# A change to a kernel

A Trainium2 kernel in raw Bass. Each change is traced through the code before it is run; then its result is given, and at the end why.

## The inputs

The reference program's inputs, by name, type and shape:

~~~text
x: float32 [64, 64, 128]
ctx_1024: float32 [64, 64, 128]
mask_BxS2_fk1: float32 [64, 64]
mask_BxS2_ik0: int32 [64, 64]
L0_xattn_Wq: float32 [128, 1024]
L0_xattn_Wk: float32 [128, 1024]
L0_xattn_Wv: float32 [128, 1024]
L0_xattn_Wo: float32 [1024, 128]
L0_ffn_rW1: float32 [128, 512]
L0_ffn_rb1: float32 [512]
L0_ffn_rW2: float32 [512, 512]
L0_ffn_rb2: float32 [512]
L0_ffn_rW3: float32 [512, 8]
L0_ffn_rb3: float32 [8]
L0_ffn_eW1: float32 [8, 128, 512]
L0_ffn_eb1: float32 [8, 512]
L0_ffn_eW2: float32 [8, 512, 128]
L0_ffn_eb2: float32 [8, 128]
L1_xattn_q_w: float32 [128, 128]
L1_xattn_q_b: float32 [128]
L1_xattn_k_w: float32 [128, 128]
L1_xattn_k_b: float32 [128]
L1_xattn_v_w: float32 [128, 128]
L1_xattn_v_b: float32 [128]
L1_ffn_kernel: bfloat16 [128, 128]
L1_ffn_input_scale: float32 [1]
L1_ffn_kernel_scale: float32 [1]
L1_ffn_bias: bfloat16 [128]
L2_xattn_Wq: float32 [128, 128]
L2_xattn_bq: float32 [128]
L2_xattn_Wk: float32 [128, 128]
L2_xattn_bk: float32 [128]
L2_xattn_Wv: float32 [128, 128]
L2_xattn_bv: float32 [128]
L2_xattn_Wo: float32 [128, 128]
L2_xattn_bo: float32 [128]
L2_ffn_router_w: float32 [8, 128]
L2_ffn_w1: float32 [8, 512, 128]
L2_ffn_b1: float32 [8, 512]
L2_ffn_w2: float32 [8, 128, 512]
L2_ffn_b2: float32 [8, 128]
L3_xattn_q_w: float32 [128, 128]
L3_xattn_q_b: float32 [128]
L3_xattn_k_w: float32 [128, 128]
L3_xattn_k_b: float32 [128]
L3_xattn_v_w: float32 [128, 128]
L3_xattn_v_b: float32 [128]
L3_xattn_o_w: float32 [128, 128]
L3_xattn_o_b: float32 [128]
L3_ffn_router_w: float32 [8, 128]
L3_ffn_experts_bias: float32 [8]
L3_ffn_w1: float32 [8, 128, 256]
L3_ffn_w3: float32 [8, 128, 256]
L3_ffn_w2: float32 [8, 256, 128]
L3_ffn_sw1: float32 [1, 128, 256]
L3_ffn_sw3: float32 [1, 128, 256]
L3_ffn_sw2: float32 [1, 256, 128]
~~~

## The kernel

This version passes the check below. Parts that the changes do not touch are left out, as marked.

~~~python
from contextlib import ExitStack
import numpy as np
import concourse.bass as bass
from concourse import mybir
F32 = mybir.dt.float32
F32R = mybir.dt.float32r
BF16 = mybir.dt.bfloat16
U32 = mybir.dt.uint32
I32 = mybir.dt.int32
ALU = mybir.AluOpType
ACT = mybir.ActivationFunctionType
AX = mybir.AxisListType.X
P = 128
# ... lines 14 to 16 left out
TILES = TOKENS // P
# ... lines 18 to 20 left out
UNIT = 4
# ... lines 22 to 58 left out
class Step:
    def __init__(self, i, off, stride=2):
        self.i, self.off, self.stride = i, off, stride
    def minus(self, n):
        return Step(self.i, self.off - n, self.stride)
    def at(self, k, c):
        rest = k * self.off + c
        if self.i is None:
            return rest
        by = self.i * (self.stride * k)
        return by + rest if rest >= 0 else by - (-rest)
    def inside(self, n):
        return self.i is not None or 0 <= self.off < n
    def past(self, n):
        return self.i is not None or self.off >= n
    @property
    def parity(self):
        return self.off % 2
def pipelined(eng, n, lag, body, unroll=2):
    first = (lag + unroll - 1) // unroll * unroll
    for s in range(first):
        body(Step(None, s))
    with eng.Fori(first // unroll, n // unroll) as i:
        for off in range(unroll):
            body(Step(i, off, unroll))
    for s in range(n, n + lag):
        body(Step(None, s))
def tile_of(buffer, u, k=1, c=0):
    at = u.at(k, c)
    if isinstance(at, int):
        return buffer[:, at, :]
    return buffer[:, bass.ds(at, 1), :].rearrange("p a c -> p (a c)")
class Core:
    def __init__(self, nc, stack, args):
# ... lines 93 to 96 left out
        self.mean = self.sb("mean", [P, TILES])
        self.rstd = self.sb("rstd", [P, TILES])
# ... lines 99 to 102 left out
    def sb(self, name, shape, dt=F32, stack=None):
        return (stack or self.stack).enter_context(self.nc.sbuf_tensor(name, shape, dt))
    def sem(self, name):
        return self.stack.enter_context(self.nc.semaphore(name))
# ... lines 107 to 113 left out
def token_stats(core, dve, ready, u):
    dve.wait_ge(ready, u.at(1, 1))
    dve.wait_ge(ready, 1)
    core.nc.vector.bn_stats(tile_of(core.stats, u), tile_of(core.x, u))
def add_and_norm(core, dve, added, u, y, base):
    x_u = tile_of(core.x, u)
    core.nc.vector.tensor_tensor(x_u, y, base if base is not None else x_u, ALU.add).then_inc(added, 1)
    token_stats(core, dve, added, u)
def norm_scale(core, dve, nth):
# ... lines 123 to 127 left out
    nc.vector.tensor_tensor(core.mean[:], even, odd, ALU.add)
# ... lines 129 to 131 left out
    nc.vector.tensor_scalar(core.mean[:], core.mean[:], 0.5, None, ALU.mult)
# ... lines 133 to 139 left out
    nc.vector.reciprocal(core.rstd[:], std[:]).then_inc(newton, 1)
    dve.wait_ge(newton, 5 * nth + 1)
    nc.vector.tensor_tensor(half[:], core.rstd[:], core.rstd[:], ALU.mult).then_inc(newton, 1)
# ... lines 143 to 147 left out
    nc.vector.tensor_tensor(core.rstd[:], core.rstd[:], half[:], ALU.mult).then_inc(newton, 1)
# ... lines 149 to 152 left out
def normalize(core, u, out, rstd, sem, k=1, c=0):
    at = u.at(k, c)
    one = slice(at, at + 1) if isinstance(at, int) else bass.ds(at, 1)
    ins = core.nc.vector.tensor_scalar(out, tile_of(core.x, u, k, c), core.mean[:, one], rstd[:, one],
                                       ALU.subtract, ALU.mult)
    if sem is not None:
        ins.then_inc(sem, 1)
def allocate(core, names, stack=None):
    for group in names:
        core.groups[group] = GROUPS[group]
        core.loaded[group] = core.sem("loaded_" + group)
        core.loads[group] = DMA_INC * len(GROUPS[group])
# ... lines 165 to 173 left out
def load_and_first_stats(core, names):
# ... lines 175 to 178 left out
    with nc.Block() as block:
        @block.sync
        def _(sp):
            for q in range(quarters):
                part = slice(q * tiles, (q + 1) * tiles)
# ... lines 184 to 192 left out
def halved_step(s):
    return Step(s.i, s.off // 2, s.stride // 2)
def wide_attention(core, nth, later):
    nc, args, w = core.nc, core.args, core.w
    hd = 64
    scale = hd ** -0.5
    slots = 4
    with ExitStack() as stack:
        sb = lambda name, shape, dt=F32: core.sb("wide_" + name, shape, dt, stack)
        sem = lambda name: core.stage_sem("wide_" + name)
# ... lines 203 to 228 left out
        scored, topped, shifted, exped, masked = sem("scored"), sem("topped"), sem("shifted"), sem("exped"), sem("masked")
        summed, safe, inverted = sem("summed"), sem("safe"), sem("inverted")
        pt_made, pt_taken, headed, normed = sem("pt_made"), sem("pt_taken"), sem("headed"), sem("normed")
        ht_made, ht_taken, made_y, added = sem("ht_made"), sem("ht_taken"), sem("made_y"), sem("added")
        settled = sem("settled")
        s_bank, p_bank, t_bank, o_bank = core.bank[0:2], core.bank[2:4], core.bank[4:6], core.bank[6:8]
        half = lambda n: slice(SEQ * n, SEQ * n + SEQ)
        by_pair = lambda bank: bank[:].rearrange("p (f d) -> p f d", d=hd)
        LAG = 5
        def stages(s):
            return s.minus(1), s.minus(3), s.minus(4), s.minus(5)
        with nc.Block() as block:
            @block.sync
            def _(sp):
                def body(s):
                    if s.off % 2 == 0 and s.inside(TILES):
                        q = halved_step(s)
                        slot = q.off % slots
                        if s.past(8):
                            sp.wait_ge(masked, q.at(4, -12))
                        at = q.at(1, 0)
                        one = lambda k: slice(k * at, k * at + k) if isinstance(at, int) else bass.ds(q.at(k, 0), k)
                        sp.dma_start(ctx[slot][:].rearrange("p (t k) -> p t k", t=2), args["ctx_t"][:, one(2), :]
                                     ).then_inc(landed[slot], DMA_INC)
                        sp.dma_start(mask_row[slot][:], args["mask_f_rows"][one(1), :].to_broadcast([P, 2 * P])
                                     ).then_inc(landed[slot], DMA_INC)
                        sp.dma_start(key_mask[slot][:], args["mask_f_keys"][:, one(2), :]).then_inc(landed[slot], DMA_INC)
# ... lines 256 to 259 left out
            def _(pool):
# ... lines 261 to 265 left out
                def mask_ctx(q):
                    slot = q.off % slots
                    pool.wait_ge(landed[slot], q.minus(slot).at(3 * DMA_INC // slots, 3 * DMA_INC))
                    if q.past(slots):
# ... lines 270 to 290 left out
            def _(dve):
                norm_scale(core, dve, nth)
                arrived(core, dve, "wide")
                nc.vector.tensor_tensor(query_scale[:], core.rstd[:], w["mask_f_col"][:], ALU.mult).then_inc(query_ready, 1)
                dve.wait_ge(query_ready, 1)
                nc.vector.scalar_tensor_tensor(query_shift[:], core.mean[:], -1.0, query_scale[:], ALU.mult, ALU.mult
                                               ).then_inc(query_ready, 1)
                def body(s):
                    p, b, c, d = stages(s)
                    if d.inside(TILES):
                        dve.wait_ge(inverted, d.at(1, 1))
                        dve.wait_ge(headed, d.at(1, 1))
                        if d.past(1):
                            dve.wait_ge(ht_made, d.at(2, 0))
                        for h2 in range(2):
                            nc.vector.tensor_tensor(heads_out[:, :, h2], by_pair(o_bank[h2]),
                                                    inverse[d.parity][:, :, h2].unsqueeze(2).to_broadcast([P, PAIRS, hd]), ALU.mult
                                                    ).then_inc(normed, 1)
# ... lines 309 to 312 left out
                    if b.inside(TILES):
# ... lines 314 to 316 left out
                        if b.past(2):
                            dve.wait_ge(pt_made, b.at(2, -2))
                        for h2 in range(2):
                            dve.wait_ge(topped, b.at(2, 1 + h2))
                            nc.vector.tensor_tensor(probs[b.parity][:, :, h2], by_pair(s_bank[h2]),
                                                    top[:, h2].unsqueeze(2).to_broadcast([P, PAIRS, SEQ]), ALU.subtract
                                                    ).then_inc(shifted, 1)
# ... lines 324 to 331 left out
                    if d.inside(TILES):
                        dve.wait_ge(made_y, d.at(1, 1))
                        add_and_norm(core, dve, added, d, o_bank[0][:, 0:P], None)
# ... lines 335 to 342 left out
            def _(act):
# ... lines 344 to 348 left out
                def body(s):
                    p, b, c, d = stages(s)
                    if s.off % 2 == 0 and s.inside(TILES):
                        for t in range(2):
                            at = s.at(1, t)
                            one = slice(at, at + 1) if isinstance(at, int) else bass.ds(at, 1)
                            ins = nc.scalar.activation(xhat[:, t], tile_of(core.x, s, 1, t), ACT.Identity,
                                                       bias=query_shift[:, one], scale=query_scale[:, one])
# ... lines 357 to 361 left out
                    if c.inside(TILES):
                        for n in range(2):
                            act.wait_ge(v_made, c.at(2, 1 + n))
                            if n == 0 and c.past(1):
# ... lines 366 to 376 left out
                    if b.inside(TILES):
                        for h2 in range(2):
                            act.wait_ge(shifted, b.at(2, 1 + h2))
                            nc.scalar.activation(probs[b.parity][:, :, h2], probs[b.parity][:, :, h2], ACT.Exp, scale=scale
                                                 ).then_inc(exped, 1)
                    if s.off % 2 == 0 and s.inside(TILES):
# ... lines 383 to 386 left out
                        if q.past(1):
# ... lines 388 to 391 left out
            def _(pe):
                arrived(core, pe, "ident", "wide")
                pe.wait_ge(split_low, 2)
                def project(bank, chunks, high, low, rows_high, rows_low, made):
                    for k, f in enumerate(chunks):
                        at, out = slice(f * P, f * P + P), bank[:, k * 2 * P:(k + 1) * 2 * P]
# ... lines 398 to 401 left out
                def body(s):
                    p, b, c, d = stages(s)
                    if b.inside(TILES):
                        pe.wait_ge(q_taken, b.at(2, 4 - 2 * (b.off % 2)))
                        pe.wait_ge(k_taken, b.at(2, 4 - 2 * (b.off % 2)))
                        if b.past(1):
                            pe.wait_ge(shifted, b.at(2, 0))
# ... lines 409 to 417 left out
                    if d.inside(TILES):
                        pe.wait_ge(normed, d.at(2, 2))
# ... lines 420 to 449 left out
                    if p.inside(TILES):
                        q = halved_step(p if p.off % 2 == 0 else p.minus(1))
                        pe.wait_ge(high_taken, q.at(1, 1))
                        pe.wait_ge(low_taken, q.at(1, 1))
                        for n in range(2):
                            if c.inside(TILES):
                                pe.wait_ge(v_taken, c.at(2, 1 + n))
                            elif p.past(1):
# ... lines 458 to 474 left out
                    if c.inside(TILES):
                        pe.wait_ge(pt_taken, c.at(2, 2))
                        pe.wait_ge(v_taken, c.at(2, 2))
                        if d.inside(TILES):
                            pe.wait_ge(added, d.at(1, 1))
# ... lines 480 to 486 left out
                    if s.off % 2 == 0 and s.inside(TILES):
# ... lines 488 to 491 left out
                        elif q.past(1):
# ... lines 493 to 498 left out
def duo_of(buffer, u):
    at = u.at(2, 0)
    span = slice(at, at + 2) if isinstance(at, int) else bass.ds(at, 2)
    return buffer[:, span, :]
def narrow_attention(core, nth, name, over_keys, masked_keys, later=()):
    nc, w, args = core.nc, core.w, core.args
    hd = D // HEADS
    scale = hd ** -0.5
    projects = name != "attn1"
    flat = "p t c -> p (t c)"
    with ExitStack() as stack:
        sb = lambda n, shape, dt=F32: core.sb(f"{name}_{n}", shape, dt, stack)
        sem = lambda n: core.stage_sem(f"{name}_{n}")
        ctx = [sb(f"ctx{n}", [P, 2, P]) for n in range(4)]
        shift = sb("shift", [P, TILES])
# ... lines 514 to 543 left out
        scored, topped, shifted, exped = sem("scored"), sem("topped"), sem("shifted"), sem("exped")
        v_made, v_taken = sem("v_made"), sem("v_taken")
        pt_made, pt_taken, headed = sem("pt_made"), sem("pt_taken"), sem("headed")
        halved, summed, inverted, scaled, normed = sem("halved"), sem("summed"), sem("inverted"), sem("scaled"), sem("normed")
        ht_made, ht_taken, made_y = sem("ht_made"), sem("ht_taken"), sem("made_y")
        based_ready, added = sem("based_ready"), sem("added")
# ... lines 550 to 557 left out
        with nc.Block() as block:
            @block.sync
            def _(sp):
                start_loads(core, sp, later)
                def body(s):
                    if s.inside(DUOS):
                        slot = s.off % 4
                        if s.past(4):
                            sp.wait_ge(v_made, s.at(1, -3))
                        at = s.at(2, 0)
                        part = slice(at, at + 2) if isinstance(at, int) else bass.ds(at, 2)
# ... lines 569 to 571 left out
            def _(pool):
# ... lines 573 to 587 left out
                def body(s):
                    u = s.minus(3)
                    if u.inside(DUOS) and not over_keys:
                        for t in range(2):
                            pool.wait_ge(exped, u.at(2, 1 + t))
                            if u.past(1):
# ... lines 594 to 598 left out
                        if u.past(2):
                            pool.wait_ge(headed, u.at(1, -1))
                        for b in range(2):
                            rows = slice(SEQ * b, SEQ * b + SEQ)
# ... lines 603 to 610 left out
                    u = s.minus(1)
                    if u.inside(DUOS):
                        if masked_keys:
                            if u.past(2):
# ... lines 615 to 617 left out
                        if u.past(1):
# ... lines 619 to 623 left out
                    u = s.minus(3)
                    if u.inside(DUOS):
                        if u.past(2):
                            pool.wait_ge(added, u.at(1, -1))
# ... lines 628 to 632 left out
            def _(dve):
                norm_scale(core, dve, nth)
                nc.vector.scalar_tensor_tensor(shift[:], core.mean[:], -1.0, core.rstd[:], ALU.mult, ALU.mult
# ... lines 636 to 655 left out
                def body(s):
                    f, c, b = s.minus(4), s.minus(3), s.minus(2)
                    if f.inside(DUOS) and over_keys:
# ... lines 659 to 662 left out
                        nc.vector.tensor_tensor(
                            heads[:].rearrange("p t (h d) -> p (t h) d", d=hd), pv[:, :, 0:hd],
                            inverse[:].unsqueeze(2).to_broadcast([P, 2 * HEADS, hd]), ALU.mult).then_inc(normed, 1)
                        if not projects:
                            dve.wait_ge(normed, f.at(1, 1))
                            dve.wait_ge(based_ready, f.at(1, 1))
                            nc.vector.tensor_tensor(duo_of(core.x, f), heads[:], based[f.parity][:], ALU.add).then_inc(added, 1)
# ... lines 670 to 672 left out
                    if c.inside(DUOS) and not over_keys:
# ... lines 674 to 678 left out
                        if c.past(1):
                            dve.wait_ge(scaled, c.at(2, 0))
                        nc.vector.reciprocal(inverse[:], total[:]).then_inc(inverted, 1)
                    if f.inside(DUOS) and projects:
                        dve.wait_ge(made_y, f.at(1, 1))
                        dve.wait_ge(based_ready, f.at(1, 1))
                        nc.vector.tensor_tensor(duo_of(core.x, f).rearrange(flat), y_bank[:, 256:512],
                                                based[f.parity][:].rearrange(flat), ALU.add).then_inc(added, 1)
                        duo_stats(f)
                    if b.inside(DUOS):
                        tops(b, (2, 3))
                        if b.past(2):
# ... lines 691 to 701 left out
                        ins.then_inc(shifted, 1)
                        if not over_keys:
                            dve.wait_ge(v_made, b.at(1, 1))
                            if b.past(2):
# ... lines 706 to 709 left out
                def duo_stats(f):
                    dve.wait_ge(added, f.at(1, 1))
                    for t in range(2):
                        nc.vector.bn_stats(tile_of(core.stats, f, 2, t), tile_of(core.x, f, 2, t))
                pipelined(dve, DUOS, 4, body, 4)
            @block.scalar
            def _(act):
# ... lines 717 to 719 left out
                def body(s):
                    f, c, b, p = s.minus(4), s.minus(3), s.minus(2), s.minus(1)
# ... lines 722 to 731 left out
                    def take_probs(t):
                        for n in range(2):
                            act.wait_ge(pt_made, c.at(4, 2 * t + n + 1))
                            if n == 0 and c.past(1):
# ... lines 736 to 740 left out
                    if p.inside(DUOS):
                        act.wait_ge(projected, p.at(1, 1))
                        if p.past(2):
                            act.wait_ge(scored, p.at(1, -1))
                        nc.scalar.activation(col_t[p.parity][:], p_bank[:, 256:512], ACT.Identity, bias=w[col_b][:, 0:1]
                                             ).then_inc(qk_taken, 1)
                        nc.scalar.activation(row_t[p.parity][:].rearrange(flat), p_bank[:, 0:256], ACT.Identity,
                                             bias=w[row_b][:, 0:1]).then_inc(qk_taken, 1)
                    if s.inside(DUOS):
                        if s.past(2):
                            act.wait_ge(xt_made, s.at(1, -1))
                        for t in range(2):
                            at = s.at(2, t)
                            one = slice(at, at + 1) if isinstance(at, int) else bass.ds(at, 1)
                            ins = nc.scalar.activation(xhat[s.parity][:, t], tile_of(core.x, s, 2, t), ACT.Identity,
                                                       bias=shift[:, one], scale=core.rstd[:, one])
# ... lines 757 to 759 left out
                    if b.inside(DUOS):
                        if over_keys:
                            act.wait_ge(v_made, b.at(1, 1))
                            if b.past(2):
# ... lines 764 to 766 left out
                            for h2 in range(2):
                                rows = slice(SEQ * h2, SEQ * h2 + SEQ)
# ... lines 769 to 772 left out
                        act.wait_ge(shifted, b.at(1, 1))
                        for t in range(2):
                            part = probs[b.parity][:, t].rearrange("p h k -> p (h k)")
                            nc.scalar.activation(part, part, ACT.Exp, scale=scale).then_inc(exped, 1)
                pipelined(act, DUOS, 4, body, 4)
            @block.tensor
            def _(pe):
# ... lines 780 to 785 left out
                half = lambda b: slice(SEQ * b, SEQ * b + SEQ)
                def scores(u):
                    pe.wait_ge(spread, u.at(1, 1))
                    if u.past(1):
                        pe.wait_ge(shifted, u.at(1, 0))
                    if masked_keys:
                        pe.wait_ge(mask_staged, u.at(1, 1))
                    row_tiles = [slice(32 * j, 32 * j + 32) for j in range(4)]
# ... lines 794 to 806 left out
                def heads_back(u):
                    pe.wait_ge(normed, u.at(1, 1))
# ... lines 809 to 811 left out
                def x_back(u):
                    pe.wait_ge(xhat_ready, u.at(1, 1))
                    if u.past(2):
                        pe.wait_ge(v_taken, u.at(1, -1))
                    if u.past(1):
# ... lines 817 to 820 left out
                def probs_back(u, t):
                    pe.wait_ge(exped, u.at(2, 1 + t))
                    for n in range(2):
                        if t == 1:
                            pe.wait_ge(pt_taken, u.at(4, 1 + n))
                        elif u.past(1):
# ... lines 827 to 833 left out
                def outputs(u):
# ... lines 835 to 838 left out
                    else:
                        if u.past(1):
                            pe.wait_ge(added, u.at(1, 0))
# ... lines 842 to 849 left out
                def project(u):
                    pe.wait_ge(xt_taken, u.at(1, 1))
                    pe.wait_ge(ctx_landed[u.off % 4], u.minus(u.off % 4).at(4, DMA_INC))
# ... lines 853 to 856 left out
                def values(u):
                    now = u.minus(-1)
                    if now.inside(DUOS):
                        pe.wait_ge(qk_taken, now.at(2, 2))
                    elif u.past(1):
# ... lines 862 to 874 left out
                def attend(u, t):
                    if t == 0:
                        pe.wait_ge(v_taken, u.at(1, 1))
                        if u.past(1):
                            if projects:
                                pe.wait_ge(added, u.at(1, 0))
                            else:
                                pe.wait_ge(normed, u.at(1, 0))
# ... lines 883 to 892 left out
                def attend_over_queries(u):
                    pe.wait_ge(scaled, u.at(2, 2))
                    if u.past(1):
                        pe.wait_ge(ht_taken, u.at(1, 0))
                    for t in range(2):
                        for g in range(2):
                            for j in range(4):
                                f = 4 * g + j
                                ins = nc.tensor.matmul(
                                    h_bank[32 * j:32 * j + 32, (2 * t + g) * P:(2 * t + g + 1) * P],
                                    v_bd[u.parity][:, t, f].rearrange("p b h d -> p (b h d)"),
                                    probs[u.parity][:, t, 2 * f:2 * f + 2].rearrange("p h l -> p (h l)"), start=True, stop=True)
                    ins.then_inc(headed, 1)
                def body(s):
                    f, c, b, p = s.minus(4), s.minus(3), s.minus(2), s.minus(1)
                    if b.inside(DUOS):
                        scores(b)
                    if f.inside(DUOS) and over_keys and projects:
                        heads_back(f)
                    if p.inside(DUOS):
                        x_back(p)
                    if c.inside(DUOS) and over_keys:
                        probs_back(c, 0)
                    if f.inside(DUOS) and projects:
                        outputs(f)
                    if p.inside(DUOS):
                        project(p)
                    if c.inside(DUOS):
                        if over_keys:
                            attend(c, 0)
                            probs_back(c, 1)
                        else:
                            attend_over_queries(c)
                    if b.inside(DUOS):
                        values(b)
                    if c.inside(DUOS) and over_keys:
                        attend(c, 1)
                pipelined(pe, DUOS, 4, body, 4)
def prepare_mask(core):
    nc, w = core.nc, core.w
    with nc.Block() as block:
        @block.vector
        def _(dve):
            arrived(core, dve, "mask_i")
            nc.vector.tensor_copy(w["batch_rows_bf"][:], w["batch_rows"][:])
            nc.vector.tensor_scalar(w["minus_huge"][:], w["mask_i_rows"][:], 0.0, MASKED, ALU.is_gt, ALU.mult)
def unit_of(buffer, u):
    at = u.at(UNIT, 0)
    span = slice(at, at + UNIT) if isinstance(at, int) else bass.ds(at, UNIT)
    return buffer[:, span, :].rearrange("p a c -> p (a c)")
def units(eng, body):
    with eng.Fori(0, UNITS) as i:
        body(Step(i, 0, 1))
def units_but_last(eng, body):
    body(Step(None, 0), True)
    with eng.Fori(1, UNITS - 1) as i:
        body(Step(i, 0, 1), True)
    body(Step(None, UNITS - 1), False)
def quantize(core, eng, done, count, value, parts, out):
    nc = core.nc
    power, rounded = parts
    nc.vector.tensor_scalar(power.bitcast(U32), value.bitcast(U32), 0x7F800000, None, ALU.bitwise_and).then_inc(done, 1)
    eng.wait_ge(done, count(1))
    nc.vector.tensor_scalar(power, power, 2.0 ** -6, 1.5 * 2.0 ** 20, ALU.max, ALU.mult).then_inc(done, 1)
    eng.wait_ge(done, count(2))
    nc.vector.tensor_tensor(rounded, value, power, ALU.add).then_inc(done, 1)
    eng.wait_ge(done, count(3))
    nc.vector.tensor_tensor(rounded, rounded, power, ALU.subtract).then_inc(done, 1)
    eng.wait_ge(done, count(4))
    nc.vector.tensor_scalar(power, rounded, 2.0 ** 64 / 470 * 2.0 ** 64, 0.0, ALU.mult, ALU.mult).then_inc(done, 1)
    eng.wait_ge(done, count(5))
    nc.vector.tensor_tensor(out, rounded, power, ALU.add).then_inc(done, 1)
QUANTIZE_STEPS = 6
def fp8_product(core, nth):
    nc, w = core.nc, core.w
    with ExitStack() as stack:
        sb = lambda n, shape, dt=F32: core.sb("fp8_" + n, shape, dt, stack)
        sem = lambda n: core.stage_sem("fp8_" + n)
        x_bf = sb("x_bf", [P, UNIT, P], BF16)
        value, power, rounded = (sb(n, [P, UTOK]) for n in ("value", "power", "rounded"))
        x_q = sb("x_q", [P, UTOK], BF16)
        x_qt = sb("x_qt", [P, UTOK], BF16)
        kernel_q = sb("kernel_q", [P, P], BF16)
# ... lines 976 to 983 stand in the diff
        t_bank, y_bank = core.bank[0], core.bank[1]
        t_bf = t_bank[:].bitcast(BF16)[:, 0:UTOK]
        with nc.Block() as block:
            @block.vector
# ... lines 988 to 993 stand in the diff
                dve.wait_ge(prepared, 1)
                nc.vector.tensor_scalar(value[:, 0:P], w["fp8_kernel"][:], inverses[:, 1:2], None, ALU.mult).then_inc(prepared, 1)
# ... lines 996 to 1019 stand in the diff
            @block.gpsimd
            def _(pool):
                arrived(core, pool, "fp8")
                def body(u):
                    pool.wait_ge(y_cast, u.at(1, 2))
                    if u.past(1):
                        pool.wait_ge(added, u.at(1, 0))
# ... lines 1027 to 1040 stand in the diff
                    if more:
                        scale_x(u.minus(-1))
                    act.wait_ge(xt_made, u.at(1, 1))
                    nc.scalar.copy(x_qt[:], t_bf).then_inc(xt_taken, 1)
                    act.wait_ge(made_y, u.at(1, 1))
                    if u.past(1):
                        act.wait_ge(y_summed, u.at(1, 0))
                    nc.scalar.activation(y_bf[:], y_bank[:], ACT.Copy, scale=product[:, 0:1]).then_inc(y_cast, 1)
                scale_x(Step(None, 0))
                units_but_last(act, body)
            @block.tensor
            def _(pe):
                pe.wait_ge(k_rounding, QUANTIZE_STEPS)
                def body(u):
                    pe.wait_ge(rounding, u.at(QUANTIZE_STEPS, QUANTIZE_STEPS))
                    for t in range(UNIT):
                        ins = nc.tensor.transpose(t_bf[:, t * P:t * P + P], x_q[:, t * P:t * P + P], ident_bf[:])
                    ins.then_inc(xt_made, 1)
                    pe.wait_ge(xt_taken, u.at(1, 1))
                    pe.wait_ge(y_cast, u.at(1, 1))
                    for t in range(UNIT):
                        ins = nc.tensor.matmul(y_bank[:, t * P:t * P + P], x_qt[:, t * P:t * P + P], kernel_q[:],
                                               start=True, stop=True)
                    ins.then_inc(made_y, 1)
                units(pe, body)
def unit_stats(core, dve, added, u):
    dve.wait_ge(added, u.at(1, 1))
    dve.wait_ge(added, 1)
    for t in range(UNIT):
        core.nc.vector.bn_stats(tile_of(core.stats, u, UNIT, t), tile_of(core.x, u, UNIT, t))
BLOCKS = 2 * TILES + EXPERTS
SLOT_ROWS = BLOCKS * P
PAD_TOKEN = -SLOT_ROWS % TOKENS
GATHERS = 8
STAGED = 4
def sparse_experts(core, nth, name, out=None):
    nc, w = core.nc, core.w
    gated = name == "moe3"
    nf = 2 if gated else 4
    hid_cols = nf * P
    cols = w[name + "_pack"].shape[2]
    w2_at = 2 * hid_cols if gated else hid_cols
    b1_at, b2_at = 1024, 1028
    first_e = 1 if gated else 0
    rows = nc.dram_tensor(name + "_rows", (TOKENS, D), F32).ap()
    results = nc.dram_tensor(name + "_results", (SLOT_ROWS + 2 * TOKENS, D), F32).ap()
    by_token = lambda ap: ap.rearrange("(p t) c -> p t c", p=P)
    choices = 2 * TILES
    with ExitStack() as stack:
        sb = lambda n, shape, dt=F32: core.sb(f"{name}_{n}", shape, dt, stack)
        sem = lambda n: core.stage_sem(f"{name}_{n}")
        shift = sb("shift", [P, TILES])
        xhat = [sb(f"xhat{n}", [P, UNIT, P]) for n in range(4)]
        logits_t = [sb(f"logits_t{n}", [P, P]) for n in range(2)]
        x_t = sb("x_t", [P, UNITS if gated else 2, UTOK])
        logits = sb("logits", [P, TILES, EXPERTS])
        match = sb("match", [P, TILES, EXPERTS])
        best = sb("best", [P, 2, TILES])
        first = sb("first", [P, TILES])
        one_hot = sb("one_hot", [P, 2, TILES, EXPERTS])
        chosen = sb("chosen", [P, TILES * EXPERTS], BF16)
        per_tile = sb("per_tile", [P, 2])
        before = sb("before", [P, 2, (TILES + 1) * EXPERTS], BF16)
        counts_u = sb("counts_u", [P, EXPERTS], U32)
        blocks_of = sb("blocks_of", [P, EXPERTS])
        sums = sb("sums", [P, EXPERTS, EXPERTS])
        ends, starts = sb("ends", [P, EXPERTS]), sb("starts", [P, EXPERTS])
        ranks = sb("ranks", [P, TILES, EXPERTS])
        placed = sb("placed", [P, 2, TILES, EXPERTS])
        pos = sb("pos", [P, choices])
        pos_u = sb("pos_u", [P, choices], U32)
        split_u = sb("split_u", [P, 2, choices], U32)
        split = sb("split", [P, 2, choices])
        hot = sb("hot", [P, choices * (P // 2 + BLOCKS)])
        row_hot = hot[:, 0:choices * P // 2].bitcast(BF16).rearrange("p (g r) -> p g r", g=choices)
        block_hot = hot[:, choices * P // 2:].bitcast(BF16).rearrange("p (g k b) -> p g k b", g=choices, k=2)
        y_in = hot[:, 0:2 * TILES * P].rearrange("p (k t c) -> p k t c", k=2, c=P)
        in_block = sb("in_block", [P, choices, BLOCKS], BF16)
        table = sb("table", [P, 2, BLOCKS])
        dest_f, padding = sb("dest_f", [P, BLOCKS]), sb("padding", [P, BLOCKS])
# ... lines 1121 to 1146 left out
        second_ready, second_added, added, stored = sem("second_ready"), sem("second_added"), sem("added"), sem("stored")
# ... lines 1148 to 1159 left out
        with nc.Block() as block:
            def store_unit(sp, u):
                sp.wait_ge(added, u + 1)
                part = slice(u * UNIT, (u + 1) * UNIT)
                sp.dma_start(out.rearrange("(t p) c -> p t c", p=P)[:, part], core.x[:, part]).then_inc(stored, DMA_INC)
            @block.sync
            def _(sp):
# ... lines 1167 to 1171 left out
                for u in range(UNITS):
                    part = slice(u * UNIT, (u + 1) * UNIT)
# ... lines 1174 to 1181 left out
            def _(pool):
                arrived(core, pool, "route")
                for q in range(UNITS):
                    pool.wait_ge(hot_made, 2 * q + 1)
                    g = slice(8 * q, 8 * q + 8)
# ... lines 1187 to 1191 left out
                for s in range(BLOCKS + 6):
                    if s < BLOCKS:
                        if s >= GATHERS:
                            pool.wait_ge(turned, s - GATHERS + 1)
                        nc.gpsimd.indirect_dma_start(
                            x_rows[s % GATHERS][:], None, rows, bass.IndirectOffsetOnAxis(ap=source[:, s:s + 1], axis=0)
                        ).then_inc(gathered[s % GATHERS], DMA_INC)
                    b = s - 6
                    if b >= 0:
                        pool.wait_ge(y_taken, place[b] + 1)
                        nc.gpsimd.indirect_dma_start(
                            results, bass.IndirectOffsetOnAxis(ap=dest[:, b:b + 1], axis=0), y_rows[b % GATHERS][:], None
                        ).then_inc(scattered[b % GATHERS], DMA_INC)
                pool.wait_ge(y_taken, len(order))
                for u in range(UNITS):
                    pool.wait_ge(second_ready, u + 1)
                    part = slice(u * UNIT, (u + 1) * UNIT)
                    nc.gpsimd.tensor_tensor(core.x[:, part], core.x[:, part], y_in[:, 1, part], ALU.add).then_inc(second_added, 1)
            @block.vector
            def _(dve):
                norm_scale(core, dve, nth)
                arrived(core, dve, name, "route")
                for u in range(UNITS):
# ... lines 1215 to 1217 left out
                    for t in range(UNIT):
                        at = u * UNIT + t
                        ins = nc.vector.tensor_scalar(xhat[u % 4][:, t], core.x[:, at], core.mean[:, at:at + 1],
                                                      core.rstd[:, at:at + 1], ALU.subtract, ALU.mult)
# ... lines 1222 to 1230 left out
                for n2 in range(2):
                    dve.wait_ge(logits_made, UNITS // 2 * (n2 + 1))
                    made = logits_bank[n2][:].rearrange("p (t e) -> p t e", e=32)[:, :, 0:EXPERTS]
                    part = slice(TILES // 2 * n2, TILES // 2 * (n2 + 1))
# ... lines 1235 to 1273 left out
                for q in range(UNITS):
                    g = slice(8 * q, 8 * q + 8)
# ... lines 1276 to 1297 left out
                def stage(b):
# ... lines 1299 to 1301 left out
                    nc.vector.tensor_copy(staged[b % STAGED][:], w[name + "_pack"][:, bass.ds(e, 1), :].rearrange("p a c -> p (a c)")
# ... lines 1303 to 1333 left out
                for u in range(UNITS):
# ... lines 1335 to 1340 left out
                    ins.then_inc(added, 1)
                    if out is None:
                        dve.wait_ge(added, u + 1)
# ... lines 1344 to 1346 left out
            def _(act):
# ... lines 1348 to 1363 left out
                nc.scalar.activation(lean[:], apart[:], ACT.Tanh, scale=0.5).then_inc(leaned, 1)
                for q in range(UNITS):
                    act.wait_ge(hot_made, 2 * q + 1)
                    g, k = slice(8 * q, 8 * q + 8), 8 * q // TILES
                    nc.scalar.activation(block_hot[:, g, 0], in_block[:, g], ACT.Copy, scale=w["route_p"][:, k:k + 1]).then_inc(hot_act, 1)
                def stage(b):
# ... lines 1370 to 1372 left out
                    nc.scalar.copy(staged[b % STAGED][:], w[name + "_pack"][:, bass.ds(e, 1), :].rearrange("p a c -> p (a c)")
# ... lines 1374 to 1378 left out
                for n in range(len(order) + 1):
# ... lines 1380 to 1385 left out
                    if items(n - 1):
# ... lines 1387 to 1394 left out
                        else:
                            if m >= 2:
                                act.wait_ge(y_made, m - 1)
                            for f in range(nf):
                                ins = nc.scalar.activation(hidden[m % 2][:, f], hid_bank[m % 2][:, f * P:(f + 1) * P], ACT.Gelu,
                                                           bias=staged[b % STAGED][:, b1_at + f:b1_at + f + 1])
# ... lines 1401 to 1404 left out
                for u in range(UNITS):
                    act.wait_ge(y_landed[u], 2 * DMA_INC)
                    for t in range(UNIT):
                        at = u * UNIT + t
                        ins = nc.scalar.activation(y_in[:, 1, at], y_in[:, 1, at], ACT.Copy, scale=weight[:, 1, at:at + 1])
                    ins.then_inc(second_ready, 1)
            @block.tensor
            def _(pe):
# ... lines 1413 to 1443 left out
                at = slice(0, rank_cols)
# ... lines 1445 to 1447 left out
                at = slice(rank_cols, rank_cols + EXPERTS)
# ... lines 1449 to 1495 left out
class RingUses:
    def __init__(self, s):
        now, before = s.inside(UNITS), s.minus(1).inside(UNITS)
# ... lines 1499 to 1509 left out
        at = self.position(name, k)
# ... lines 1511 to 1516 left out
def capacity_experts(core, nth):
# ... lines 1518 to 1522 left out
    with ExitStack() as stack:
        sb = lambda n, shape, dt=F32: core.sb(f"moe0_{n}", shape, dt, stack)
        sem = lambda n: core.stage_sem(f"moe0_{n}")
# ... lines 1526 to 1556 left out
        y_made, added = sem("y_made"), sem("added")
# ... lines 1558 to 1561 left out
        with nc.Block() as block:
# ... lines 1563 to 1577 left out
            def _(dve):
# ... lines 1579 to 1627 left out
                def outputs(u, g):
                    dve.wait_ge(outs_made, u.at(2, 1 + g))
                    experts_g = slice(half_e * g, half_e * g + half_e)
# ... lines 1631 to 1636 left out
                def body(s):
                    if s.inside(UNITS):
                        for t in range(UNIT):
                            normalize(core, s, xhat[s.parity][:, t], core.rstd, xhat_ready if t == UNIT - 1 else None, UNIT, t)
# ... lines 1641 to 1650 left out
                    u = s.minus(2)
                    if u.inside(UNITS):
                        dve.wait_ge(y_made, u.at(1, 1))
                        nc.vector.tensor_tensor(unit_of(core.x, u), small[:], unit_of(core.x, u), ALU.add).then_inc(added, 1)
                        unit_stats(core, dve, added, u)
                    u = s.minus(1)
# ... lines 1657 to 1666 left out
            def _(act):
# ... lines 1668 to 1672 left out
                def body(s):
# ... lines 1674 to 1677 left out
                    def expert(e):
                        bank = bank_of("expert", e)
                        for f in range(nf):
                            ins = nc.scalar.activation(hidden[e % 2][:, f], bank[:, f * COLS:(f + 1) * COLS], ACT.Relu,
                                                       bias=w["moe0_b1"][:, e * nf + f:e * nf + f + 1])
# ... lines 1683 to 1686 left out
                    now, before = s.inside(UNITS), s.minus(1).inside(UNITS)
                    if now:
                        act.wait_ge(transposed, s.at(1, 1))
                        nc.scalar.copy(x_high[:], t_bank[:]).then_inc(high_taken, 1)
                        if s.past(1):
                            act.wait_ge(r1_split, s.at(nf, 0))
                        for f in range(nf):
                            bank = bank_of("router1", f)
                            nc.scalar.activation(router1[:, f], bank[:], ACT.Relu, bias=w["moe0_rb1"][:, f:f + 1]
# ... lines 1696 to 1700 left out
                    if now:
                        for f in range(nf):
                            bank = bank_of("router2", f)
                            nc.scalar.activation(router2[:, f], bank[:], ACT.Relu, bias=w["moe0_rb2"][:, f:f + 1]
                                                 ).then_inc(ring_taken, 1)
                    if now:
                        act.wait_ge(lt_made, s.at(1, 1))
                        nc.scalar.activation(logits_t[:], t_bank[0:EXPERTS, :], ACT.Identity, bias=w["moe0_rb"][:, 0:1]
# ... lines 1709 to 1730 left out
            def _(pe):
                arrived(core, pe, "ident", "moe0", "moe_const")
                pe.wait_ge(zeroed, 1)
                def body(s):
                    uses = RingUses(s)
                    u = s.minus(1)
# ... lines 1737 to 1752 left out
                    def output(e):
                        wait_taken("expert", e)
                        if e % half_e == 0 and u.past(1):
                            pe.wait_ge(outs_taken, u.at(2, -1 + e // half_e))
                        at = slice(e % half_e * COLS, (e % half_e + 1) * COLS)
# ... lines 1758 to 1766 left out
                    if now:
# ... lines 1768 to 1774 left out
                        for f in range(nf):
                            bank, at = bank_of("router1", f), slice(f * P, f * P + P)
# ... lines 1777 to 1787 left out
                    if now:
# ... lines 1789 to 1791 left out
                        for g in range(nf):
                            bank, at = bank_of("router2", g), slice(g * P, g * P + P)
# ... lines 1794 to 1805 left out
                    for e in range(1, EXPERTS + 1):
# ... lines 1807 to 1810 left out
                        if now and e == 1:
                            pe.wait_ge(lt_taken, s.at(1, 1))
                            if s.past(2):
                                pe.wait_ge(added, s.at(1, -1))
# ... lines 1815 to 1834 left out
                    if before:
# ... lines 1836 to 1838 left out
                        for t in range(UNIT):
                            at = slice(t * P, t * P + P)
# ... lines 1841 to 1855 left out
        core = Core(nc, stack, args)
# ... lines 1857 to 1978 left out
~~~

## The check

Each version is built for the chip and then run in the instruction-level simulator with its race detector on. The run must end, and the outputs must be finite and agree with the reference within bounds. A version can fail by a data race, a semaphore race, a deadlock, NaN or inf, wrong values, a read of memory that it has not written, or a refusal by the build. The simulator fills memory that was never written with NaN and refuses most reads of bytes that still belong to an earlier tile.

## Change 1, to the kernel above

~~~diff
--- before.py
+++ after.py
@@ -976,8 +976,9 @@
         ident_bf = sb("ident_bf", [P, P], BF16)
         inverses = sb("inverses", [P, 2])
         product = sb("product", [P, 1])
+        shift = sb("shift", [P, TILES])
         y_bf, y_biased = sb("y_bf", [P, UTOK], BF16), sb("y_biased", [P, UTOK], BF16)
-        prepared, k_rounding, normed = sem("prepared"), sem("k_rounding"), sem("normed")
+        prepared, k_rounding, normed, shifted = sem("prepared"), sem("k_rounding"), sem("normed"), sem("shifted")
         valued = sem("valued")
         rounding, xt_made, xt_taken = sem("rounding"), sem("xt_made"), sem("xt_taken")
         made_y, y_cast, y_summed, added = sem("made_y"), sem("y_cast"), sem("y_summed"), sem("added")
@@ -988,6 +989,7 @@
             def _(dve):
                 norm_scale(core, dve, nth)
                 arrived(core, dve, "fp8", "ident")
+                nc.vector.scalar_tensor_tensor(shift[:], core.mean[:], -1.0, core.rstd[:], ALU.mult, ALU.mult).then_inc(shifted, 1)
                 nc.vector.tensor_copy(ident_bf[:], w["ident"][:])
                 nc.vector.tensor_tensor(product[:], w["fp8_scales"][:, 0:1], w["fp8_scales"][:, 1:2], ALU.mult)
                 nc.vector.reciprocal(inverses[:], w["fp8_scales"][:]).then_inc(prepared, 1)
@@ -996,24 +998,16 @@
                 dve.wait_ge(prepared, 2)
                 quantize(core, dve, k_rounding, lambda n: n, value[:, 0:P], (power[:, 0:P], rounded[:, 0:P]), kernel_q[:])
                 dve.wait_ge(k_rounding, QUANTIZE_STEPS)
-                def norm(u):
-                    for t in range(UNIT):
-                        normalize(core, u, x_bf[:, t], core.rstd, normed if t == UNIT - 1 else None, UNIT, t)
                 def quantize_x(u):
                     dve.wait_ge(valued, u.at(1, 1))
                     if u.past(1):
                         dve.wait_ge(xt_made, u.at(1, 0))
                     quantize(core, dve, rounding, lambda n: u.at(QUANTIZE_STEPS, n), value[:], (power[:], rounded[:]), x_q[:])
                 def body(u, more):
-                    if more:
-                        norm(u.minus(-1))
                     if u.past(1):
                         unit_stats(core, dve, added, u.minus(1))
                     if more:
                         quantize_x(u.minus(-1))
-                    dve.wait_ge(y_summed, u.at(1, 1))
-                    nc.vector.tensor_tensor(unit_of(core.x, u), unit_of(core.x, u), y_biased[:], ALU.add).then_inc(added, 1)
-                norm(Step(None, 0))
                 quantize_x(Step(None, 0))
                 units_but_last(dve, body)
                 unit_stats(core, dve, added, Step(None, UNITS - 1))
@@ -1027,14 +1021,28 @@
                     nc.gpsimd.tensor_tensor(y_biased[:].rearrange("p (t c) -> p t c", t=UNIT),
                                             y_bf[:].rearrange("p (t c) -> p t c", t=UNIT),
                                             w["fp8_bias"][:].unsqueeze(1).to_broadcast([P, UNIT, P]), ALU.add).then_inc(y_summed, 1)
+                    pool.wait_ge(y_summed, u.at(1, 1))
+                    nc.gpsimd.tensor_tensor(unit_of(core.x, u), unit_of(core.x, u), y_biased[:], ALU.add).then_inc(added, 1)
                 units_but_last(pool, lambda u, more: body(u))
             @block.scalar
             def _(act):
                 norm_root(core, act, nth)
                 act.sem_inc(y_cast, 1)
                 act.wait_ge(prepared, 2)
+                act.wait_ge(shifted, 1)
+                act.wait_ge(k_rounding, 3)
                 def scale_x(u):
+                    if u.past(1):
+                        act.wait_ge(valued, u.at(1, 0))
+                    for t in range(UNIT):
+                        at = u.at(UNIT, t)
+                        one = slice(at, at + 1) if isinstance(at, int) else bass.ds(at, 1)
+                        ins = nc.scalar.activation(x_bf[:, t], tile_of(core.x, u, UNIT, t), ACT.Identity,
+                                                   bias=shift[:, one], scale=core.rstd[:, one])
+                    ins.then_inc(normed, 1)
                     act.wait_ge(normed, u.at(1, 1))
+                    if u.past(1):
+                        act.wait_ge(rounding, u.at(QUANTIZE_STEPS, -3))
                     nc.scalar.activation(value[:], x_bf[:].rearrange("p t c -> p (t c)"), ACT.Copy, scale=inverses[:, 0:1]
                                          ).then_inc(valued, 1)
                 def body(u, more):
~~~

### Trace

1. The hunks in order.
   - Allocation: new SBUF `shift` [P, TILES] fp32 and new semaphore `shifted`.
   - DVE prologue: a `scalar_tensor_tensor` writes `shift` from `core.mean` and `core.rstd` and increments `shifted`.
   - DVE body: `norm` is removed, along with the `y_summed` wait and the add into `core.x`.
   - Pool body: a wait on `y_summed`, then the add into `core.x` with `added`.
   - ACT: waits on `shifted` 1 and `k_rounding` 3. `scale_x` now writes `x_bf` with four Identity activations, increments and waits `normed`, and waits on `valued` and on `rounding`.

2. `shift`. Its bytes are written once, on DVE, before ACT passes `act.wait_ge(shifted, 1)`. The inputs come from `norm_scale`, whose last printed write of `rstd` carries `.then_inc(newton, 1)`. Lines 149 to 152, which would hold the wait after it, are left out. `narrow_attention` issues the same `scalar_tensor_tensor` straight after `norm_scale`, so nothing printed shows a gap. The operands are fp32 SBUF with shape [P, TILES] throughout, legal on VectorE. The tile takes only TILES × 4 bytes per partition.

3. `value` is shared by the kernel quantization and unit 0. DVE writes `value[:, 0:P]` (second `prepared`), then `quantize` reads it at step 1 (bitwise and) and step 3 (`rounded, value, power, ALU.add`). Steps 4 to 6 read `rounded` and `power` only. Could ACT overwrite it early, now that `normed` no longer comes from DVE after the kernel quantization? `act.wait_ge(k_rounding, 3)` is met only when step 3 completes, which is the last read. `prepared` 2 covers the write and `inverses`.

4. `value` between units. `scale_x(u)` waits `rounding >= u.at(6, -3)`. For u=1 that is 3; for u=2 it is 9; for the last unit U-1 it is 6(U-1)-3. Unit u-1 increments up to counts 6(u-1)+1 … 6(u-1)+6, so 6u-3 is its step 3, again the last read of `value`. Inside the loop the Step is (i, 1, 1): `rest` = 6-3 = 3 and `by` = 6i, giving 6i+3 for unit i+1, which agrees. Then `valued` reaches u+1 and DVE's `quantize_x` waits for u+1. In the other direction, step 1 of unit u needs `valued` u+1, so no older data is read.

5. `x_bf`. The writer is now ACT, in four instructions, with the increment on the last. The Trainium skill says the ScalarE queue is strict FIFO, and `act.wait_ge(normed, u.at(1, 1))` stands between the last write and the Copy that reads `x_bf`. Reuse: before unit u's writes, `valued >= u`, so Copy number u-1 has completed; u=0 skips it through `past(1)`. For i=1 in the loop, unit 2 waits for `valued` 2. DVE no longer touches `x_bf`.

6. `core.x`. ACT reads unit u+1 in body(u), while Pool may be adding into unit u or an earlier one; the slices `at(UNIT, ..)` differ. Can Pool write unit u+1 while ACT still reads it? Pool waits `y_cast >= u+3` for that unit, and that increment comes from ACT's body(u+1), issued after the `normed` wait for unit u+1. This orders the write after the read. DVE's `unit_stats(u-1)` waits `added >= u`, which is the Pool add of unit u-1, and only that add increments `added`. Unit 0: body 0 skips the stats; body 1 waits 1; the trailing call waits UNITS.

7. Pool neighbours. The add into `core.x` reads `y_biased`, written by the preceding Pool instruction; the skill warns that consecutive Pool instructions are no barrier between cores, and `pool.wait_ge(y_summed, u.at(1, 1))` stands between them. The next trip writes `y_biased` only after `added >= u`, now met by Pool's own earlier add: trip 1 waits 1, trip 2 waits 2, and the last waits UNITS-1. That order is closed. The engine is legal: `core.x` and `y_biased` both lie in SBUF, so no PSUM is touched. The mixed fp32 and bf16 operands are the removed DVE add's; the Pool instruction above also takes bf16 input. `y_bf` is still guarded by ACT's `y_summed >= u`.

8. Could the waits form a cycle? ACT body 0 calls `scale_x(1)`, which needs `rounding` 3 from `quantize_x(0)`; that needs `valued` 1 from the initial `scale_x(0)`. For general u, ACT body(u) needs step 3 of `quantize_x(u)`, issued in DVE body(u-1). That body first waits `added >= u-1`, i.e. Pool unit u-2, which follows ACT body(u-2). `quantize_x(u)` needs `valued` u+1 from ACT body(u-1) and `xt_made` u from PE unit u-1. PE unit u-1 needs `rounding` 6u and, from earlier units, `xt_taken` and `y_cast`. Every dependence points to an earlier trip. In the last trip `more` is False, so nothing waits for unit UNITS.

9. Semaphores. `added` is incremented only by Pool, `normed` and `valued` only by ACT, `rounding`, `k_rounding` and `shifted` only by DVE. Each wait is thus met by one ordered series. The ACT `y_cast` pre-increment is unchanged.

10. PSUM and PE. `t_bank` is rewritten for unit u after PE waited `xt_taken` u in its previous trip; `y_bank` after `y_cast >= u+1`. Neither was moved. `x_q` still waits for `xt_made` on DVE.

11. Values. `(x - mean) * rstd` becomes `x * rstd + (-mean * rstd)`, the same quantity with a fused rounding, stored to bf16 as before. A rare element may round to the other side of a bf16 or fp8 step, and a later router could see that small difference. The attention stages already normalize this way, with the same Identity bias and scale forms, so a large drift is not indicated.

12. Weighing: no access was found unordered and no count wrong. The riskiest new access is ACT's overwrite of `value` while DVE may still be quantizing; it is closed by `act.wait_ge(rounding, u.at(QUANTIZE_STEPS, -3))` and, for unit 0, `act.wait_ge(k_rounding, 3)`. What remains is numeric rounding and the unseen end of `norm_scale`. The forecast is that the version passes.

Verdict before the run: it passes the check (chance of passing: 88 in 100).

### Result

The version passed the check. It also gave the right result on a Trainium2 chip.

## Why change 1 passed

A near version failed with a data race:

~~~text
RaceCondition: Single-core race (core 0)
WRITE(fp8_value) without proper synchronization with prior op READ(fp8_value) which is DVE instruction #1059, but this WRITE is only synchronized with DVE instructions through #1056.
Prior Instruction I-8305 : DVE TensorTensor wait:S[fp8_k_rounding]>=2 out=[dt.float32@fp8_rounded_set:[[512, 128], [1, 128]]] in=[dt.float32@fp8_value_set:[[512, 128], [1, 128]], dt.float32@fp8_power_set:[[512, 128], [1, 128]]] op=AluOpType.add  update:S[fp8_k_rounding]++1
[cut]
~~~

From that version to this one:

~~~diff
--- before.py
+++ after.py
@@ -1017,4 +1017,6 @@
                 def body(u):
                     pool.wait_ge(y_cast, u.at(1, 2))
+                    if u.past(1):
+                        pool.wait_ge(added, u.at(1, 0))
                     nc.gpsimd.tensor_tensor(y_biased[:].rearrange("p (t c) -> p t c", t=UNIT),
                                             y_bf[:].rearrange("p (t c) -> p t c", t=UNIT),
@@ -1029,4 +1031,5 @@
                 act.wait_ge(prepared, 2)
                 act.wait_ge(shifted, 1)
+                act.wait_ge(k_rounding, 3)
                 def scale_x(u):
                     if u.past(1):
@@ -1039,4 +1042,6 @@
                     ins.then_inc(normed, 1)
                     act.wait_ge(normed, u.at(1, 1))
+                    if u.past(1):
+                        act.wait_ge(rounding, u.at(QUANTIZE_STEPS, -3))
                     nc.scalar.activation(value[:], x_bf[:].rearrange("p t c -> p (t c)"), ACT.Copy, scale=inverses[:, 0:1]
                                          ).then_inc(valued, 1)
~~~

The easiest place to break is `value`. DVE uses `value[:, 0:P]` to quantize the fp8 kernel, and ACT's first `scale_x` then overwrites it. With `norm` gone from DVE, `normed` is ACT's own increment and no longer follows the kernel quantization. The line that keeps this right is `act.wait_ge(k_rounding, 3)`. Within `quantize`, `value` is read by the bitwise and, then by `nc.vector.tensor_tensor(rounded, value, power, ALU.add)`, whose completion is increment 3; the later steps read `rounded` and `power` only.

The near version lacks that wait. Its message names the read as DVE #1059, an add that waits `fp8_k_rounding` >= 2, so it is step 3. The write is synchronized only through #1056. Counting back three from step 3 gives the write of `value[:, 0:P]`, which is what `act.wait_ge(prepared, 2)` covers. The message does not print the writer; it is likely unit 0's Copy into `value`.

For later units the same read is covered by `act.wait_ge(rounding, u.at(QUANTIZE_STEPS, -3))`: 3 for unit 1, 9 for unit 2. A version lacking only that line was not run.

The deciding rule, a write must wait for the last read on another engine, comes from the code and the message; the skill's overview also says engines synchronize only through semaphores.

The trace in hindsight. The forecast was right, and step 3 decided it: it named the pair that the near version's message shows and the wait that closes it. Step 4's counts recompute: 6u-3 is step 3 of unit u-1.

Step 8 is false in "Every dependence points to an earlier trip". DVE body(u-1) needs `valued` u+1 from ACT body(u-1), the same trip. No cycle follows, since that `scale_x(u)` needs from DVE only step 3 of `quantize_x(u-1)`, issued in DVE body(u-2).

Step 6 is false, though harmless, in "Pool may be adding into unit u" while ACT reads unit u+1. Pool's unit u waits `y_cast` >= u+2, which ACT increments only at the end of body(u), after that read, so Pool can be at unit u-1 at most.

Step 2 rested on the left-out end of `norm_scale` and on another stage's use of it; the pass settles that in the simulator. Step 11's doubt about rounding is settled for the check and by the right result on the chip.

To carry over. When work that fed a semaphore moves to the engine that waits on it, check which other reads of a shared buffer that wait used to cover. Then count the new wait to the last instruction that reads the buffer, with the first trip checked separately.
